# A change to a kernel

A Trainium2 kernel in raw Bass. Each change is traced through the code before it is run; then its result is given, and at the end why.

## The inputs

From the reference program:

~~~python
kernel_name = 'mk_dlrm_tower_d1_rec_r8_f79c23'
~~~

The reference program's inputs, by name, type and shape:

~~~text
r_dense_features: float32 [2048, 128]
ids: int32 [2048, 26]
tbl_0: float32 [1000, 128]
tbl_1: float32 [12500, 128]
tbl_2: float32 [1000, 128]
tbl_3: float32 [125000, 128]
tbl_4: float32 [1250, 128]
tbl_5: float32 [1000, 128]
tbl_6: float32 [12500, 128]
tbl_7: float32 [12500, 128]
tbl_8: float32 [1000, 128]
tbl_9: float32 [1250, 128]
tbl_10: float32 [1250, 128]
tbl_11: float32 [1000, 128]
tbl_12: float32 [1000, 128]
tbl_13: float32 [1250, 128]
tbl_14: float32 [12500, 128]
tbl_15: float32 [1000, 128]
tbl_16: float32 [12500, 128]
tbl_17: float32 [1000, 128]
tbl_18: float32 [12500, 128]
tbl_19: float32 [12500, 128]
tbl_20: float32 [1000, 128]
tbl_21: float32 [1000, 128]
tbl_22: float32 [1250, 128]
tbl_23: float32 [1000, 128]
tbl_24: float32 [1250, 128]
tbl_25: float32 [1000, 128]
W_top1: float32 [607, 512]
b_top1: float32 [512]
W_top2: float32 [512, 256]
b_top2: float32 [256]
W_top3: float32 [256, 1]
~~~

## The kernel

This version passes the check below. Lines that stand in the diff are not repeated here, as marked.

~~~python
import numpy as np
import concourse.bass as bass
# ... lines 3 to 27 stand in the diff
        pairs += [(r, s) for r in range(r0, r0 + BAND) for s in range(r0 + BAND - 1, SIDE)]
    pairs.append((SIDE - 1, SIDE - 1))
    for i in range(BAND - 1):
        pairs += [(r0 + i, s) for r0 in range(0, SIDE - 1, BAND) for s in range(r0 + i, r0 + BAND - 1)]
    return pairs
def pair_rows():
    rows = []
    for r, s in pair_list():
        a, b = sorted((ORDER[r], ORDER[s + 1]))
        rows.append(DIM + a * FEATURES - a * (a + 1) // 2 + (b - a - 1))
    assert len(set(rows)) == PAIRS
    return rows
def dlrm_tower(nc, dense, ids_gathered, ids_looked_up, tables, w1_dense, w1_pairs, b1, w2, b2, w3, out):
    fp32, fp32r = mybir.dt.float32, mybir.dt.float32r
    i32, i16, u32 = mybir.dt.int32, mybir.dt.int16, mybir.dt.uint32
    ALU, ACT = mybir.AluOpType, mybir.ActivationFunctionType
# ... lines 44 to 187 stand in the diff
        zeroed, const_ready = sem("zeroed"), sem("const_ready")
        hot_used = sem("hot_used")
        embeds_done = sem("embeds_done")
# ... lines 191 to 199 stand in the diff
        h2_ready = sem("h2_ready")
        y_ready = sem("y_ready")
        w_high = sem("w_high")
        stage_zeroed, w1_sum = sem("stage_zeroed"), sem("w1_sum")
        mix_zeroed = sem("mix_zeroed")
        table_low = sem("table_low")
        hot_ready = sem("hot_ready")
        turn_done = sem("turn_done")
        dense_low = sem("dense_low")
        z_low = sem("z_low")
        h1_low = sem("h1_low")
        w_low = sem("w_low")
        block = ctx.enter_context(nc.Block())
        def wait(engine, semaphore, count):
            if count > 0:
                engine.wait_ge(semaphore, count)
        def run(parts):
# ... lines 217 to 275 stand in the diff
                    .then_inc(lids_in[k % LIDS], 16)
            def drow(t):
                use = GROUP_NO[t, len(GROUP[t]) - 1]
                wait(sp, embeds_done, use - ROW_SLOTS + 1)
                sp.dma_start(rows[:, use % ROW_SLOTS, len(GROUP[t][-1]) - 1, :], dense[t * TILE:(t + 1) * TILE, :]) \
                    .then_inc(dense_in[t % 2], 16)
            def weights_load():
                sp.dma_start(w1_stage[:, 0, :], w1_pairs[0:128, :]).then_inc(weights_in, 16)
                sp.dma_start(w1_stage[:, 1, :], w1_pairs[128:256, :]).then_inc(weights_in, 16)
                sp.wait_ge(stage_zeroed, 1)
                sp.dma_start(w1_stage[0:KCH[2], 2, :], w1_pairs[256:PAIRS, :]).then_inc(weights_in, 16)
                sp.dma_start(w1_stage[:, 3, :], w1_dense[0:DIM, :]).then_inc(weights_in, 16)
                sp.dma_start(w1_stage[:, 4, :], w1_dense[DIM:2 * DIM, :]).then_inc(weights_in, 16)
                sp.dma_start(w2_stage[:, :, :], w2.rearrange("(c p) n -> p c n", p=128)).then_inc(weights_in, 16)
                sp.dma_start(w3_sb[:, :], w3).then_inc(weights_in, 16)
                sp.dma_start(b1_sb[:, :], b1).then_inc(weights_in, 16)
                sp.dma_start(b2_sb[:, :], b2).then_inc(weights_in, 16)
            sp.dma_start(gather_ids[:, 0, :], ids_gathered[:, 0, :]).then_inc(first_ids_in, 16)
            run({"load": load, "lids": load_lids, "drow": drow, "weights_load": weights_load})
        @block.gpsimd
        def _(pool):
            pool.memset(ident[:, :], 0.0).then_inc(zeroed, 1)
            pool.iota(row_number_i[:, :], pattern=[[1, CHUNKS]], base=0, channel_multiplier=CHUNKS) \
                .then_inc(zeroed, 1)
            pool.wait_ge(zeroed, 2)
# ... lines 301 to 312 stand in the diff
                    for q, f in enumerate(group):
                        if f < FEATURES - 1:
                            g = f - FEWEST
                            pool.indirect_dma_start(
                                out=rows[:, use % ROW_SLOTS, q, :], out_offset=None, in_=tables[GATHERED[g]],
                                in_offset=bass.IndirectOffsetOnAxis(ap=gather_ids[:, t, g:g + 1], axis=0),
                            ).then_inc(rows_in[use % ROW_SLOTS], 16)
        def rows_landed(use):
            return 16 * sum(len([f for f in GROUP[t][e] if f < FEATURES - 1])
                            for t, e in GROUP_USES[use % ROW_SLOTS:use + 1:ROW_SLOTS])
# ... lines 323 to 347 stand in the diff
                pe.wait_ge(rows_in[n % ROW_SLOTS], rows_landed(n))
                if e == len(GROUP[t]) - 1:
                    pe.wait_ge(dense_in[t % 2], 16 * (t // 2 + 1))
                wait_emb_bank(pe, use)
# ... lines 352 to 397 stand in the diff
                    pe.matmul(bank, w1l[0:k, c, cols], high, start=False, stop=False)
                    last = pe.matmul(bank, w1h[0:k, c, cols], low, start=False, stop=(c == 2))
# ... lines 400 to 492 stand in the diff
            def z(u, c):
# ... lines 494 to 510 stand in the diff
                act.wait_ge(mlp_full, mlp_use[use] + 1)
# ... lines 512 to 520 stand in the diff
                    act.wait_ge(w1_sum, 1)
                if j < 4:
                    act.activation(w1h[:, j, :], w1_stage[:, j, :], ACT.Copy).then_inc(w_high, 1)
# ... lines 524 to 545 stand in the diff
            def embed(t, e):
                if e < len(GROUP[t]) - 1:
                    return
                use, n = ("embed", t, e), len(GROUP[t][e])
                dve.wait_ge(emb_placed, placed[use])
# ... lines 551 to 567 stand in the diff
                    dve.wait_ge(weights_in, 16 * 9)
                    dve.tensor_tensor(w1_stage[:, 3, :], w1_stage[:, 3, :], w1_stage[:, 4, :], ALU.add) \
                        .then_inc(w1_sum, 1)
                dve.wait_ge(w_high, j + 1)
                if j < 4:
                    dve.tensor_tensor(w1l[:, j, :], w1_stage[:, j, :], w1h[:, j, :].bitcast(fp32), ALU.subtract) \
                        .then_inc(w_low, 1)
                else:
                    half = slice(2 * (j - 4), 2 * (j - 4) + 2)
                    dve.tensor_tensor(w2l[:, half, :], w2_stage[:, half, :], w2h[:, half, :].bitcast(fp32),
                                      ALU.subtract).then_inc(w_low, 1)
            dve.memset(w1_stage[:, 2, :], 0.0).then_inc(stage_zeroed, 1)
# ... lines 580 to 586 stand in the diff
    ids = np.asarray(inputs["ids"])
    w1 = np.asarray(inputs["W_top1"])
    low_ids = np.ascontiguousarray(ids[:, LOOKED_UP].T).view(np.int16)[:, 0::2]
    arrays = {
        "dense": np.ascontiguousarray(inputs["r_dense_features"]),
        "ids_gathered": np.ascontiguousarray(ids[:, GATHERED].reshape(-1, 128, len(GATHERED)).transpose(1, 0, 2)),
        "ids_looked_up": np.ascontiguousarray(low_ids),
        "w1_dense": np.ascontiguousarray(np.concatenate([w1[:DIM], w1[DIM + PAIRS:]])),
        "w1_pairs": np.ascontiguousarray(w1[pair_rows()]),
        "b1": np.ascontiguousarray(np.asarray(inputs["b_top1"]).reshape(-1, 128).T),
        "w2": np.ascontiguousarray(inputs["W_top2"]),
        "b2": np.ascontiguousarray(np.asarray(inputs["b_top2"]).reshape(-1, 128).T),
        "w3": np.ascontiguousarray(np.asarray(inputs["W_top3"]).reshape(-1, 128).T),
    }
    for t in range(TABLES):
        table = np.asarray(inputs[f"tbl_{t}"])
        fill = 1024 - VOCAB[t] if t in LOOKED_UP else 0
        arrays[f"table{t}"] = np.ascontiguousarray(np.pad(table, ((0, fill), (0, 0))))
    nc = bacc.Bacc("TRN2", target_bir_lowering=False, num_devices=1, dynamic_dma_scratch_size=4096)
    ap = {name: nc.dram_tensor(name, a.shape, mybir.dt.from_np(a.dtype), kind="ExternalInput").ap()
          for name, a in arrays.items()}
    out = nc.dram_tensor("y", (BATCH, 1), mybir.dt.float32, kind="ExternalOutput").ap()
    dlrm_tower(nc, ap["dense"], ap["ids_gathered"], ap["ids_looked_up"],
               [ap[f"table{t}"] for t in range(TABLES)], ap["w1_dense"], ap["w1_pairs"],
               ap["b1"], ap["w2"], ap["b2"], ap["w3"], out)
    return run_bass_kernel_spmd(nc, [arrays], core_ids=[0]).results[0]["y"]
~~~

## The check

Each version is built for the chip and then run in the instruction-level simulator with its race detector on. The run must end, and the outputs must be finite and agree with the reference within bounds. A version can fail by a data race, a semaphore race, a deadlock, NaN or inf, wrong values, a read of memory that it has not written, or a refusal by the build. The simulator fills memory that was never written with NaN and refuses most reads of bytes that still belong to an earlier tile.

## Change 1, to the kernel above

~~~diff
--- before.py
+++ after.py
@@ -3,25 +3,19 @@
 from concourse import mybir
 from contextlib import ExitStack
 BATCH, DIM, TABLES = 2048, 128, 26
-AT = {"high": 0.1, "low": 0.0, "wload": -0.626, "hots": 0.001, "g0": 0.053, "g1": 0.352, "gs": 0.159,
-      "gb": 0.083, "turn": 0.06, "pairs": 0.072, "w0": 0.108, "ws": 0.049, "z0": 0.854, "uz0": 0.574,
-      "uz1": 0.9, "l1o": 0.111, "l1s": 0.03, "l2o": 0.289, "l2s": 0.059, "l3o": 0.05, "ul1o": 0.125,
-      "ul1s": 0.045, "ul2o": 0.074, "ul2s": 0.086, "ul3o": 0.173, "look": 0.026, "em": -0.398, "em1": -0.035,
-      "es": 0.341, "e0": -0.333, "e1": 0.074, "e2": 0.653, "e3": 1.083, "ug0": 0.009, "ug1": 0.358,
-      "z6": 0.862, "em14": 0.034, "em15": -0.06, "upairs": 0.127}
 VOCAB = [1000, 12500, 1000, 125000, 1250, 1000, 12500, 12500, 1000, 1250, 1250, 1000, 1000, 1250,
          12500, 1000, 12500, 1000, 12500, 12500, 1000, 1000, 1250, 1000, 1250, 1000]
 FEATURES = TABLES + 1
 PAIRS = FEATURES * (FEATURES - 1) // 2
 HIDDEN1, HIDDEN2 = 512, 256
-BLOCK_LOOKUPS = [10] * 6 + [11] * 2
+BLOCK_LOOKUPS = [11] * 4
 LOOKUPS, FEWEST = max(BLOCK_LOOKUPS), min(BLOCK_LOOKUPS)
 LOOKED_UP = [t for t in range(TABLES) if VOCAB[t] == 1000][:LOOKUPS]
 ORDER = [t + 1 for t in LOOKED_UP] + [t + 1 for t in range(TABLES) if t not in LOOKED_UP] + [0]
 GATHERED = [f - 1 for f in ORDER[FEWEST:-1]]
 SIDE = FEATURES - 1
 BAND = 5
-BLOCK = 256
+BLOCK = 512
 def pair_list():
     pairs = []
     for r0 in range(0, SIDE - 1, BAND):
@@ -44,144 +38,152 @@
     TILE = 128
     TILES = BATCH // TILE
     BLOCKS = BATCH // BLOCK
-    UNITS = [(t, 2) for t in range(0, TILES - 2, 2)] + [(TILES - 2, 1), (TILES - 1, 1)]
-    UNIT_OF = {t + i: u for u, (t, n) in enumerate(UNITS) for i in range(n)}
+    IN_BLOCK = BLOCK // TILE
+    UNITS = [(t, 2) for t in range(0, TILES, 2)]
     def grouped(features):
         n = -(-len(features) // 4)
         return [features[len(features) * e // n:len(features) * (e + 1) // n] for e in range(n)]
-    GROUP = [grouped(list(range(BLOCK_LOOKUPS[t * TILE // BLOCK], FEATURES))) for t in range(TILES)]
+    GROUP = [grouped(list(range(BLOCK_LOOKUPS[t // IN_BLOCK], FEATURES))) for t in range(TILES)]
     GROUP_USES = [(t, e) for t in range(TILES) for e in range(len(GROUP[t]))]
     GROUP_NO = {use: n for n, use in enumerate(GROUP_USES)}
-    ROW_SLOTS = 7
+    ROW_SLOTS = 5
     WARM_UP = 22
     CHUNKS = 8
     HALF = 16
-    BURSTS = 2
     KCH = [128, 128, PAIRS - 256, DIM]
     N1, N2 = HIDDEN1 // 128, HIDDEN2 // 128
-    HOTS = 8
-    RAW, LIDS = 6, 4
+    HOTS = 6
+    LIDS = 2
     LOOKS = [(b, i) for b in range(BLOCKS) for i in range(BLOCK_LOOKUPS[b])]
-    ACT_CHUNKS = (3, 7)
     timed = []
     def at(time, *step):
         timed.append((time, len(timed), step))
+    FIRST, LENGTH, GROUP_TIME = 90.0, 84.0, 5.0
+    def begins(b):
+        return 3.0 if b == 0 else 3.0 + FIRST + LENGTH * (b - 1)
+    def ends(b):
+        return begins(b) + (FIRST if b == 0 else LENGTH)
     def look_time(k, h):
         b, i = LOOKS[k]
-        return b - 1 + (i + h / 2) / BLOCK_LOOKUPS[b] + (AT["look"] if b else 0.0)
+        if b == 0:
+            return 9.0 + 4.5 * (i + h / 2)
+        return begins(b) + 0.6 + 6.4 * (i + h / 2)
     def embed_time(t, e):
-        return ((AT["e0"], AT["e1"], AT["e2"], AT["e3"])[t] if t < 4 else t / 2 + AT["em"]) + AT["es"] * e / len(GROUP[t]) + (AT["em1"] if t % 2 else 0.0) + (
-            AT["em14"] if t == TILES - 2 else AT["em15"] if t == TILES - 1 else 0.0)
+        g = GROUP_NO[t, e] - GROUP_NO[t // IN_BLOCK * IN_BLOCK, 0]
+        return begins(t // IN_BLOCK) + GROUP_TIME * (g + 1) + 2.9
     for i in range(LOOKUPS):
-        at(-1.6 + 0.1 * i if i >= RAW else -2.0 + i / 100, "load", i)
-        at(-1.1 + 0.1 * i - AT["high"] if i >= 2 else -1.5 + i / 100, "high", i)
-        at(-1.1 + 0.1 * i + AT["low"] if i >= 2 else -1.35 + 0.05 * i, "low", i)
-    at(AT["wload"], "weights_load")
+        at(-20 + i, "load", i)
+        at(-8 + 0.1 * i if i < 2 else look_time(i - 2, 1) - 0.1, "high", i)
+        at(-7 + 0.1 * i if i < 2 else look_time(i - 2, 1) + 0.1, "low", i)
+    at(-5, "weights_load")
     for k in range(len(LOOKS)):
-        at(look_time(k - LIDS, 1) + 0.002 if k >= LIDS else -2.005 + k / 100, "lids", k)
+        at(look_time(k - LIDS, 1) + 2.0 if k >= LIDS else -30 + k, "lids", k)
+        at(look_time(k - 1, 1) + 0.02 if k else -6.5, "hots", k, 0)
+        at(look_time(k, 0) + 0.02 if k else -6.4, "hots", k, 1)
         for h in range(2):
-            at(look_time(k - 1, h) + AT["hots"] if k >= 1 else -1.4 + h / 50, "hots", k, h)
             at(look_time(k, h), "look", k, h)
+        at(look_time(k, 1) + 0.01, "look_out", k)
     for t in range(TILES):
         for e in range(len(GROUP[t])):
             at(embed_time(t, e), "embed", t, e)
         before = GROUP_NO[t, len(GROUP[t]) - 1] - ROW_SLOTS
-        at(embed_time(*GROUP_USES[before]) + 0.001 if before >= 0 else -1.9, "drow", t)
-        begin = t // 2 + (AT["g1"] if t % 2 else AT["g0"])
-        if t >= TILES - 2:
-            begin = t // 2 + (AT["ug1"] if t % 2 else AT["ug0"])
-        for n in (2 * t, 2 * t + 1):
-            for h in range(BURSTS):
-                at(begin + AT["gs"] * (n % 2) + AT["gb"] * h, "gram", n, h)
-            at(begin + AT["gs"] * (n % 2) + AT["gb"] * (BURSTS - 1), "gram_out", n)
-        at(begin + AT["gs"] + AT["gb"] * (BURSTS - 1) + AT["turn"], "turn", t)
-        at(begin + AT["gs"] + AT["gb"] * (BURSTS - 1) + AT["turn"] + AT["pairs" if t < TILES - 1 else "upairs"], "pairs", t)
+        at(embed_time(*GROUP_USES[before]) + 0.1 if before >= 0 else -3, "drow", t)
+    for b in range(BLOCKS):
+        first = b * IN_BLOCK
+        last_rows = embed_time(first + IN_BLOCK - 1, len(GROUP[first]) - 1)
+        at(last_rows - 4.6, "gram", first)
+        at(last_rows - 2.8, "gram", first + 1)
+        at(last_rows - 0.4, "gram", first + 2)
+        at(last_rows + 0.4, "gram", first + 3)
+        at(last_rows - 2.7, "turn", first)
+        at(last_rows - 0.3, "turn", first + 1)
+        at(last_rows + 1.1, "turn", first + 2)
+        at(last_rows + 1.2, "turn", first + 3)
+        at(last_rows + 1.15, "pairs", first)
+        at(last_rows + 1.25, "pairs", first + 1)
+        after = ends(b)
+        at(after + 2.0, "pairs", first + 2)
+        at(after + 2.1, "pairs", first + 3)
+        u = first // 2
+        if b < BLOCKS - 1:
+            plan = [(0.3, 5.0, 2.5, 19.0, 3.0, 27.0), (29.0, 33.0, 3.0, 47.0, 3.0, 55.0)]
+        else:
+            plan = [(0.3, 2.5, 1.5, 9.2, 1.5, 13.0), (8.8, 12.2, 1.5, 18.5, 1.5, 22.0)]
+        for v, (z_at, l1_at, l1_step, l2_at, l2_step, l3_at) in enumerate(plan):
+            for c in range(2):
+                at(after + z_at + 0.1 * c, "z", u + v, c)
+            for n in range(N1):
+                at(after + l1_at + l1_step * n, "l1", u + v, n)
+            for n in range(N2):
+                at(after + l2_at + l2_step * n, "l2", u + v, n)
+            at(after + l3_at, "l3", u + v)
     for j in range(6):
-        at(AT["w0"] + AT["ws"] * j, "weights", j)
-    for u, (t, count) in enumerate(UNITS):
-        if count == 2:
-            begin, x = t // 2 + (AT["z0"] if t < TILES - 4 else AT["z6"]), ""
-        else:
-            begin, x = t // 2 + (AT["uz1"] if t % 2 else AT["uz0"]), "u"
-        for c in range(2):
-            at(begin + 0.02 * c, "z", u, c)
-            at(begin + 0.02 * c, "z_out", u, c)
-        for n in range(N1):
-            at(begin + AT[x + "l1o"] + AT[x + "l1s"] * n, "l1", u, n)
-            at(begin + AT[x + "l1o"] + AT[x + "l1s"] * n, "h1_out", u, n)
-        begin += AT[x + "l1o"] + AT[x + "l1s"] * 3
-        for n in range(N2):
-            at(begin + AT[x + "l2o"] + AT[x + "l2s"] * n, "l2", u, n)
-        at(begin + AT[x + "l3o"] + AT[x + "l2o"] + AT[x + "l2s"], "l3", u)
+        at(58 + 2 * j, "weights", j)
     STEPS = [step for _, _, step in sorted(timed)]
-    def pair_of_looks(k):
-        first = k - LOOKS[k][1] % 2
-        return first, min(first + 1, k - LOOKS[k][1] + len([1 for b, _ in LOOKS if b == LOOKS[k][0]]) - 1)
+    STEP_NO = {step: i for i, step in enumerate(STEPS)}
     emb_bank_of, emb_before = {}, {}
-    last_step = [None] * 3
-    through = [-3, -2, -1]
+    last_step, through = [None] * 3, [-3, -2, -1]
     for now, s in enumerate(STEPS):
-        if s[0] == "embed" or (s[0] == "look" and s[2] == 0 and pair_of_looks(s[1])[0] == s[1]):
+        if s[0] == "embed" or (s[0] == "look" and s[2] == 0):
             i = through.index(min(through))
-            assert through[i] < now
             emb_bank_of[s], emb_before[s] = i, last_step[i]
-            last_step[i] = s if s[0] == "embed" else ("look", pair_of_looks(s[1])[1], 1)
-            through[i] = STEPS.index(last_step[i])
+            last_step[i] = s
+            through[i] = now if s[0] == "embed" else STEP_NO["look_out", s[1]]
+    placed = {s: i + 1 for i, s in enumerate(s for s in STEPS if s[0] in ("embed", "look_out"))}
     mlp_uses = [s for s in STEPS if s[0] in ("z", "l1", "l2", "l3")]
     mlp_use = {s: i for i, s in enumerate(mlp_uses)}
-    placed = {s: i + 1 for i, s in enumerate(s for s in STEPS if s[0] == "embed" or (
-        s[0] == "look" and s[2] == 1 and pair_of_looks(s[1])[1] == s[1]))}
-    over_raw = [s for s in placed if s[1] >= (BLOCK_LOOKUPS[0] if s[0] == "look" else 2)][0]
+    for u in range(2, len(UNITS)):
+        for t in (2 * u, 2 * u + 1):
+            assert STEP_NO["l1", u - 2, N1 - 1] < STEP_NO["embed", t, len(GROUP[t]) - 1]
     ctx = ExitStack()
     with ctx:
         def sb(name, shape, dt=fp32):
             return ctx.enter_context(nc.sbuf_tensor(name, shape, dt))
         def sem(name):
             return ctx.enter_context(nc.semaphore(name))
-        def banks(name, n):
-            return [ctx.enter_context(nc.psum_tensor(f"{name}{i}", [128, 512], fp32)) for i in range(n)]
+        def banks(name, n, width=1):
+            return [ctx.enter_context(nc.psum_tensor(f"{name}{i}", [128, 512 * width], fp32)) for i in range(n)]
         ident = sb("ident", [128, 128])
-        emb_at = nc.sbuf_base
-        emb = sb("emb", [128, 2 * BLOCK, FEATURES])
-        raw = nc.alloc_sbuf_tensor_at("raw", [128, RAW, CHUNKS * DIM], fp32, offset=emb_at + BLOCK * FEATURES * 4)
+        emb = sb("emb", [128, BLOCK, FEATURES])
         room_at = nc.sbuf_base
-        room = sb("room", [128, 2 * (N1 + 3) * BLOCK])
-        h1h = nc.alloc_sbuf_tensor_at("h1h", [128, N1, BLOCK], fp32r, offset=room_at)
-        h1l = nc.alloc_sbuf_tensor_at("h1l", [128, N1, BLOCK], fp32r, offset=room_at + N1 * BLOCK * 4)
-        zh_at = room_at + 2 * N1 * BLOCK * 4
-        zh = nc.alloc_sbuf_tensor_at("zh", [128, 3, BLOCK], fp32r, offset=zh_at)
-        zl = nc.alloc_sbuf_tensor_at("zl", [128, 3, BLOCK], fp32r, offset=zh_at + 3 * BLOCK * 4)
-        h2 = nc.alloc_sbuf_tensor_at("h2", [128, N2, BLOCK], fp32, offset=zh_at)
+        room = sb("room", [128, 2 * (N1 + 3) * 2 * TILE])
+        UNIT = 2 * TILE
+        h1h = nc.alloc_sbuf_tensor_at("h1h", [128, N1, UNIT], fp32r, offset=room_at)
+        h1l = nc.alloc_sbuf_tensor_at("h1l", [128, N1, UNIT], fp32r, offset=room_at + N1 * UNIT * 4)
+        zh_at = room_at + 2 * N1 * UNIT * 4
+        zh = nc.alloc_sbuf_tensor_at("zh", [128, 3, UNIT], fp32r, offset=zh_at)
+        zl = nc.alloc_sbuf_tensor_at("zl", [128, 3, UNIT], fp32r, offset=zh_at + 3 * UNIT * 4)
+        h2 = nc.alloc_sbuf_tensor_at("h2", [128, N2, UNIT], fp32, offset=zh_at)
         w1_stage = nc.alloc_sbuf_tensor_at("w1_stage", [128, 5, HIDDEN1], fp32, offset=room_at)
         w2_stage = nc.alloc_sbuf_tensor_at("w2_stage", [128, N1, HIDDEN2], fp32, offset=room_at + 5 * HIDDEN1 * 4)
+        table_at = nc.sbuf_base
+        table_hl = sb("table_hl", [128, LOOKUPS, 2, CHUNKS * DIM], fp32r)
+        raw = nc.alloc_sbuf_tensor_at("raw", [128, LOOKUPS, 2, CHUNKS * DIM], fp32, offset=table_at)
         rows = sb("rows", [128, ROW_SLOTS, 4, DIM])
-        table_hl = sb("table_hl", [128, LOOKUPS, 2, CHUNKS * DIM], fp32r)
         hot = sb("hot", [128, HOTS, BLOCK], fp32r)
         lids = sb("lids", [128, LIDS, BLOCK], i16)
-        dense_h = sb("dense_h", [128, 2, BLOCK], fp32r)
-        dense_l = sb("dense_l", [128, 2, BLOCK], fp32r)
+        dense_h = sb("dense_h", [128, 2, UNIT], fp32r)
+        dense_l = sb("dense_l", [128, 2, UNIT], fp32r)
         w1h = sb("w1h", [128, 4, HIDDEN1], fp32r)
         w1l = sb("w1l", [128, 4, HIDDEN1], fp32r)
         w2h = sb("w2h", [128, N1, HIDDEN2], fp32r)
         w2l = sb("w2l", [128, N1, HIDDEN2], fp32r)
         pairs = sb("pairs", [128, 2, PAIRS])
-        gram_sb = sb("gram_sb", [128, SIDE, 32])
-        turned = sb("turned", [128, SIDE, 32])
+        turned = sb("turned", [128, 2, SIDE, 32])
         gather_ids = sb("gather_ids", [128, TILES, len(GATHERED)], i32)
         w3_sb = sb("w3_sb", [128, N2])
         b1_sb = sb("b1_sb", [128, N1])
         b2_sb = sb("b2_sb", [128, N2])
         row_number = sb("row_number", [128, CHUNKS])
         row_number_i = sb("row_number_i", [128, CHUNKS], i32)
-        minus_row = sb("minus_row", [128, CHUNKS])
         y_rows = sb("y_rows", [128, TILE])
         emb_ps = banks("emb_ps", 3)
-        mix_ps = banks("mix_ps", 2)
-        mlp_ps = banks("mlp_ps", 3)
+        mix_ps = banks("mix_ps", 2, width=2)
+        mlp_ps = banks("mlp_ps", 1)
         first_ids_in, ids_in = sem("first_ids_in"), sem("ids_in")
         rows_in = [sem(f"rows_in{s}") for s in range(ROW_SLOTS)]
         dense_in = [sem(f"dense_in{s}") for s in range(2)]
-        raw_in = [sem(f"raw_in{s}") for s in range(RAW)]
+        raw_in = [sem(f"raw_in{i}") for i in range(LOOKUPS)]
         lids_in = [sem(f"lids_in{s}") for s in range(LIDS)]
         weights_in = sem("weights_in")
         y_out = sem("y_out")
@@ -191,9 +193,7 @@
         grams_done = sem("grams_done")
         mlp_full = sem("mlp_full")
         table_high = sem("table_high")
-        apart, hot_by_act = sem("apart"), sem("hot_by_act")
         emb_placed = sem("emb_placed")
-        gram_out = sem("gram_out")
         pairs_done = sem("pairs_done")
         z_high = sem("z_high")
         h1_high = sem("h1_high")
@@ -217,59 +217,55 @@
             for what, *n in STEPS:
                 if what in parts:
                     parts[what](*n)
-        def by_scalar(n):
-            return CHUNKS <= n < CHUNKS * BLOCK_LOOKUPS[0] and n % CHUNKS in ACT_CHUNKS
-        def hots_by(scalar, n):
-            return sum(by_scalar(m) == scalar for m in range(n))
         def emb_bank(use):
             return emb_ps[emb_bank_of[use]]
         def mlp_bank(use):
-            return mlp_ps[mlp_use[use] % 3]
+            i = mlp_use[use] % 3
+            return mlp_ps[0] if i == 0 else mix_ps[1][:, 512 * (i - 1):512 * i]
         def wait_emb_bank(engine, use):
             before = emb_before[use]
             if before is not None:
                 what, n, e = before
-                if what == "embed" and e == len(GROUP[n]) - 1:
+                if what == "look":
+                    engine.wait_ge(emb_placed, placed["look_out", n])
+                elif e == len(GROUP[n]) - 1:
                     engine.wait_ge(dense_low, n + 1)
                 else:
                     engine.wait_ge(emb_placed, placed[before])
+        def wait_mlp_use(engine, n):
+            what, u, *n = mlp_uses[n]
+            if what == "z":
+                engine.wait_ge(z_low, 2 * u + n[0] + 1)
+            elif what == "l1":
+                engine.wait_ge(h1_low, N1 * u + n[0] + 1)
+            elif what == "l2":
+                engine.wait_ge(h2_ready, N2 * u + n[0] + 1)
+            else:
+                engine.wait_ge(y_ready, u + 1)
+        def turned_before(step):
+            return max([t + 1 for t in range(1, TILES, 2) if STEP_NO["gram", t] < STEP_NO[step]], default=0)
         def wait_mlp_bank(engine, use):
             if mlp_use[use] >= 3:
-                what, u, *n = mlp_uses[mlp_use[use] - 3]
-                if what == "z":
-                    engine.wait_ge(z_low, 2 * u + n[0] + 1)
-                elif what == "l1":
-                    engine.wait_ge(h1_low, N1 * u + n[0] + 1)
-                elif what == "l2":
-                    engine.wait_ge(h2_ready, N2 * u + n[0] + 1)
-                else:
-                    engine.wait_ge(y_ready, u + 1)
+                wait_mlp_use(engine, mlp_use[use] - 3)
+            if mlp_use[use] % 3:
+                wait(engine, turn_done, turned_before(use))
         def samples(t):
-            return slice(t % 4 * TILE, t % 4 * TILE + TILE)
+            return slice(t % IN_BLOCK * TILE, t % IN_BLOCK * TILE + TILE)
         def dense_part(dense_x, t):
             return dense_x[:, t // 2 % 2, t % 2 * TILE:t % 2 * TILE + TILE]
-        def wide(u):
-            return TILE * UNITS[u][1]
-        def own(u):
-            t, count = UNITS[u]
-            return slice(t % 2 * TILE, t % 2 * TILE + TILE * count)
-        def dense_of(dense_x, u):
-            return dense_x[:, UNITS[u][0] // 2 % 2, own(u)]
-        def z_part(z_x, bank, u, c):
+        def z_part(z_x, bank, c):
             if c == 0:
-                return z_x[:, 0:2, own(u)], bank[:, :].rearrange("p (c s) -> p c s", c=2)[:, :, 0:wide(u)]
-            return z_x[0:KCH[2], 2, own(u)], bank[0:KCH[2], 0:wide(u)]
+                return z_x[:, 0:2, :], bank[:, :].rearrange("p (c s) -> p c s", c=2)
+            return z_x[0:KCH[2], 2, :], bank[0:KCH[2], 0:UNIT]
         @block.sync
         def _(sp):
             def load(i):
-                wait(sp, table_low, i - RAW + 1)
-                sp.dma_start(raw[:, i % RAW, :], tables[LOOKED_UP[i]].rearrange("(p c) d -> p (c d)", c=CHUNKS)) \
-                    .then_inc(raw_in[i % RAW], 16)
+                sp.dma_start(raw[:, i, 1, :], tables[LOOKED_UP[i]].rearrange("(p c) d -> p (c d)", c=CHUNKS)) \
+                    .then_inc(raw_in[i], 16)
                 if i == 2:
                     sp.dma_start(gather_ids[:, 1:TILES, :], ids_gathered[:, 1:TILES, :]).then_inc(ids_in, 16)
             def load_lids(k):
-                wait(sp, hot_ready, hots_by(False, CHUNKS * (k - LIDS + 1)))
-                wait(sp, hot_by_act, hots_by(True, CHUNKS * (k - LIDS + 1)))
+                wait(sp, hot_ready, CHUNKS * (k - LIDS + 1))
                 b, i = LOOKS[k]
                 sp.dma_start(lids[:, k % LIDS, :],
                              ids_looked_up[i:i + 1, b * BLOCK:(b + 1) * BLOCK].to_broadcast([128, BLOCK])) \
@@ -301,12 +297,12 @@
             pool.affine_select(out=ident[:, :], in_=ident[:, :], compare_op=ALU.not_equal, fill=1.0,
                                base=0, pattern=[[-1, 128]], channel_multiplier=1).then_inc(const_ready, 1)
             pool.tensor_copy(row_number[:, :], row_number_i[:, :]).then_inc(const_ready, 1)
-            pool.wait_ge(const_ready, 2)
-            pool.tensor_scalar(minus_row[:, :], row_number[:, :], -1.0, None, ALU.mult).then_inc(const_ready, 1)
             pool.wait_ge(first_ids_in, 16)
             for t in range(TILES):
                 if t == 1:
                     pool.wait_ge(ids_in, 16)
+                if t % IN_BLOCK == 0:
+                    wait(pool, grams_done, t)
                 for e, group in enumerate(GROUP[t]):
                     use = GROUP_NO[t, e]
                     wait(pool, embeds_done, use - ROW_SLOTS + 1)
@@ -323,25 +319,18 @@
         @block.tensor
         def _(pe):
             def look(k, h):
-                first, _ = pair_of_looks(k)
-                use, i = ("look", first, 0), LOOKS[k][1]
-                bank = emb_bank(use)[:, BLOCK * (k - first):BLOCK * (k - first) + BLOCK]
+                use, i = ("look", k, 0), LOOKS[k][1]
+                bank = emb_bank(use)
                 if h == 0:
-                    if k == first:
-                        wait_emb_bank(pe, use)
-                    if k < BLOCK_LOOKUPS[0]:
+                    wait_emb_bank(pe, use)
+                    if k < LOOKUPS:
                         pe.wait_ge(table_low, k + 1)
-                    elif k == BLOCK_LOOKUPS[0]:
-                        pe.wait_ge(table_low, LOOKUPS)
                 for c in range(h * CHUNKS // 2, (h + 1) * CHUNKS // 2):
                     n = k * CHUNKS + c
-                    if by_scalar(n):
-                        pe.wait_ge(hot_by_act, hots_by(True, n + 1))
-                    else:
-                        pe.wait_ge(hot_ready, hots_by(False, n + 1))
+                    pe.wait_ge(hot_ready, n + 1)
                     cols = slice(DIM * c, DIM * c + DIM)
-                    pe.matmul(bank, table_hl[:, i, 0, cols], hot[:, n % HOTS, :], start=(c == 0), stop=False)
-                    pe.matmul(bank, table_hl[:, i, 1, cols], hot[:, n % HOTS, :],
+                    pe.matmul(bank[:, :], table_hl[:, i, 0, cols], hot[:, n % HOTS, :], start=(c == 0), stop=False)
+                    pe.matmul(bank[:, :], table_hl[:, i, 1, cols], hot[:, n % HOTS, :],
                               start=False, stop=(c == CHUNKS - 1)).then_inc(hot_used, 1)
             def embed(t, e):
                 use, n = ("embed", t, e), GROUP_NO[t, e]
@@ -352,46 +341,49 @@
                 for q in range(len(GROUP[t][e])):
                     last = pe.transpose(emb_bank(use)[:, 128 * q:128 * q + 128], rows[:, n % ROW_SLOTS, q, :], ident[:, :])
                 last.then_inc(embeds_done, 1)
-            def gram(n, h):
-                t, side = n // 2, n % 2
-                bank = mix_ps[n % 2]
-                if h == 0 and side == 0:
-                    b = t // 2
-                    pe.wait_ge(emb_placed, max(
-                        [placed["look", pair_of_looks(k)[1], 1] for k in range(len(LOOKS)) if LOOKS[k][0] == b] +
-                        [placed["embed", t, e] for e in range(len(GROUP[t]))]))
-                if h == 0:
-                    wait(pe, gram_out, n - 1)
-                for q in range(h * HALF // BURSTS, (h + 1) * HALF // BURSTS):
-                    for j in range(4):
-                        s = t % 4 * TILE + 32 * j + HALF * side + q
-                        last = pe.matmul(bank[32 * j:32 * j + SIDE, SIDE * q:SIDE * q + SIDE],
-                                         emb[:, s, 1:FEATURES], emb[:, s, 0:SIDE], start=True, stop=True)
-                if h == BURSTS - 1:
-                    last.then_inc(grams_done, 1)
+            def gram(t):
+                b = t // IN_BLOCK
+                pe.wait_ge(emb_placed, max(
+                    [placed["look_out", k] for k in range(len(LOOKS)) if LOOKS[k][0] == b] +
+                    [placed["embed", t, e] for e in range(len(GROUP[t]))]))
+                wait(pe, turn_done, t - 1)
+                if t % 2:
+                    for n in range(mlp_count_before("gram", t))[-3:]:
+                        if n % 3:
+                            wait_mlp_use(pe, n)
+                for side in range(2):
+                    for q in range(HALF):
+                        for j in range(4):
+                            s = t % IN_BLOCK * TILE + 32 * j + HALF * side + q
+                            col = 512 * side + SIDE * q
+                            last = pe.matmul(mix_ps[t % 2][32 * j:32 * j + SIDE, col:col + SIDE],
+                                             emb[:, s, 1:FEATURES], emb[:, s, 0:SIDE], start=True, stop=True)
+                last.then_inc(grams_done, 1)
+            def mlp_count_before(*step):
+                return len([s for s in mlp_uses if STEP_NO[s] < STEP_NO[step]])
             def z(u, c):
                 use = ("z", u, c)
                 if c == 0:
-                    pe.wait_ge(pairs_done, sum(UNITS[u]))
+                    pe.wait_ge(pairs_done, 2 * u + 2)
                 wait_mlp_bank(pe, use)
                 for d in ((0, 1), (2,))[c]:
-                    for t in range(UNITS[u][1]):
-                        at_col = BLOCK * (d % 2) + TILE * t
+                    for t in range(2):
+                        at_col = UNIT * (d % 2) + TILE * t
                         last = pe.transpose(mlp_bank(use)[0:KCH[d], at_col:at_col + TILE],
-                                            pairs[:, (UNITS[u][0] + t) % 2, 128 * d:128 * d + KCH[d]], ident[:, :])
+                                            pairs[:, t, 128 * d:128 * d + KCH[d]], ident[:, :])
                 last.then_inc(mlp_full, 1)
             def l1(u, n):
                 use = ("l1", u, n)
-                bank, cols = mlp_bank(use)[:, 0:wide(u)], slice(128 * n, 128 * n + 128)
+                bank, cols = mlp_bank(use)[:, 0:UNIT], slice(128 * n, 128 * n + 128)
                 if u == 0 and n == 0:
                     pe.wait_ge(w_low, 6)
                 wait_mlp_bank(pe, use)
                 for c in (3, 0, 1, 2):
                     if c == 3:
-                        high, low = dense_of(dense_h, u), dense_of(dense_l, u)
-                        pe.wait_ge(dense_low, sum(UNITS[u]))
+                        high, low = dense_h[:, u % 2, :], dense_l[:, u % 2, :]
+                        pe.wait_ge(dense_low, 2 * u + 2)
                     else:
-                        high, low = zh[0:KCH[c], c, own(u)], zl[0:KCH[c], c, own(u)]
+                        high, low = zh[0:KCH[c], c, :], zl[0:KCH[c], c, :]
                         pe.wait_ge(z_low, 2 * u + c // 2 + 1)
                     k = KCH[c]
                     pe.matmul(bank, w1h[0:k, c, cols], high, start=(c == 3), stop=False)
@@ -400,93 +392,63 @@
                 last.then_inc(mlp_full, 1)
             def l2(u, n):
                 use = ("l2", u, n)
-                bank, cols = mlp_bank(use)[:, 0:wide(u)], slice(128 * n, 128 * n + 128)
+                bank, cols = mlp_bank(use)[:, 0:UNIT], slice(128 * n, 128 * n + 128)
                 wait_mlp_bank(pe, use)
                 for c in range(N1):
                     pe.wait_ge(h1_low, N1 * u + c + 1)
-                    pe.matmul(bank, w2h[:, c, cols], h1h[:, c, own(u)], start=(c == 0), stop=False)
-                    pe.matmul(bank, w2l[:, c, cols], h1h[:, c, own(u)], start=False, stop=False)
-                    last = pe.matmul(bank, w2h[:, c, cols], h1l[:, c, own(u)], start=False, stop=(c == N1 - 1))
+                    pe.matmul(bank, w2h[:, c, cols], h1h[:, c, :], start=(c == 0), stop=False)
+                    pe.matmul(bank, w2l[:, c, cols], h1h[:, c, :], start=False, stop=False)
+                    last = pe.matmul(bank, w2h[:, c, cols], h1l[:, c, :], start=False, stop=(c == N1 - 1))
                 last.then_inc(mlp_full, 1)
             def l3(u):
                 use = ("l3", u)
                 wait_mlp_bank(pe, use)
                 pe.wait_ge(h2_ready, N2 * (u + 1))
                 for c in range(N2):
-                    for t in range(UNITS[u][1]):
+                    for t in range(2):
                         last = pe.matmul(mlp_bank(use)[32 * t:32 * t + 1, 0:TILE], w3_sb[:, c:c + 1],
-                                         h2[:, c, own(u)][:, TILE * t:TILE * t + TILE], start=(c == 0), stop=(c == N2 - 1))
+                                         h2[:, c, TILE * t:TILE * t + TILE], start=(c == 0), stop=(c == N2 - 1))
                 last.then_inc(mlp_full, 1)
             pe.wait_ge(const_ready, 2)
             pe.wait_ge(mix_zeroed, 2)
             for _ in range(WARM_UP):
-                pe.matmul(mlp_ps[2][:, 0:128], ident[:, :], ident[:, :], start=True, stop=True)
+                pe.matmul(mlp_ps[0][:, 0:128], ident[:, :], ident[:, :], start=True, stop=True)
             run({"look": look, "embed": embed, "gram": gram, "z": z, "l1": l1, "l2": l2, "l3": l3})
         @block.scalar
         def _(act):
             def high(i):
-                act.wait_ge(raw_in[i % RAW], 16 * (i // RAW + 1))
-                act.activation(table_hl[:, i, 0, :], raw[:, i % RAW, :], ACT.Copy).then_inc(table_high, 1)
-            def hots(k, h):
-                for c in range(h * CHUNKS // 2, (h + 1) * CHUNKS // 2):
-                    n = k * CHUNKS + c
-                    if not by_scalar(n):
-                        continue
-                    made = hots_by(True, n)
-                    act.wait_ge(lids_in[k % LIDS], 16 * (k // LIDS + 1))
-                    wait(act, hot_used, n - HOTS + 1)
-                    if made == 0:
-                        act.wait_ge(const_ready, 3)
-                    act.activation(hot[:, n % HOTS, :], lids[:, k % LIDS, :], ACT.Abs,
-                                   bias=minus_row[:, c:c + 1]).then_inc(apart, 1)
-                    act.wait_ge(apart, made + 1)
-                    act.activation(hot[:, n % HOTS, :], hot[:, n % HOTS, :].bitcast(fp32), ACT.Relu, scale=-1.0, bias=1.0) \
-                        .then_inc(hot_by_act, 1)
-            def place(step, to, bank):
-                if step == over_raw:
-                    act.wait_ge(table_low, LOOKUPS)
-                act.activation(to, bank, ACT.Copy).then_inc(emb_placed, 1)
-            def look(k, h):
-                first, last = pair_of_looks(k)
-                if h == 0 or k < last:
-                    return
-                n, i, half = last - first + 1, LOOKS[first][1], LOOKS[k][0] % 2 * BLOCK
+                act.wait_ge(raw_in[i], 16)
+                act.activation(table_hl[:, i, 0, :], raw[:, i, 1, :], ACT.Copy).then_inc(table_high, 1)
+            def look_out(k):
+                b, i = LOOKS[k]
                 act.wait_ge(hot_used, CHUNKS * (k + 1))
-                place(("look", k, 1), emb[:, half:half + BLOCK, i:i + n],
-                      emb_bank(("look", first, 0))[:, 0:BLOCK * n].rearrange("p (k s) -> p s k", k=n))
+                act.activation(emb[:, :, i], emb_bank(("look", k, 0))[:, :], ACT.Copy).then_inc(emb_placed, 1)
             def embed(t, e):
                 use = ("embed", t, e)
                 bank, n, first = emb_bank(use), len(GROUP[t][e]), GROUP[t][e][0]
                 act.wait_ge(embeds_done, GROUP_NO[t, e] + 1)
                 if e == len(GROUP[t]) - 1:
                     act.activation(dense_part(dense_h, t), bank[:, 128 * n - 128:128 * n], ACT.Copy)
-                place(use, emb[:, samples(t), first:first + n],
-                      bank[:, 0:128 * n].rearrange("p (k s) -> p s k", k=n))
-            def gram(n):
-                t, side = n // 2, n % 2
-                act.wait_ge(grams_done, n + 1)
-                if side == 0:
-                    wait(act, turn_done, t)
-                act.activation(gram_sb[:, :, HALF * side:HALF * side + HALF].rearrange("p r q -> p q r"),
-                               mix_ps[n % 2][:, 0:SIDE * HALF].rearrange("p (q r) -> p q r", r=SIDE), ACT.Copy) \
-                    .then_inc(gram_out, 1)
+                act.activation(emb[:, samples(t), first:first + n],
+                               bank[:, 0:128 * n].rearrange("p (k s) -> p s k", k=n), ACT.Copy).then_inc(emb_placed, 1)
             def pair_copies(t):
                 act.wait_ge(turn_done, t + 1)
                 if t >= 2:
-                    act.wait_ge(mlp_full, mlp_use["z", UNIT_OF[t - 2], 1] + 1)
-                col = 0
+                    act.wait_ge(mlp_full, mlp_use["z", t // 2 - 1, 1] + 1)
+                slot, col = t % 2, 0
                 for r0 in range(0, SIDE - 1, BAND):
                     wide = SIDE - (r0 + BAND - 1)
-                    act.activation(pairs[:, t % 2, col:col + BAND * wide].rearrange("p (r s) -> p r s", r=BAND),
-                                   turned[:, r0:r0 + BAND, r0 + BAND - 1:SIDE], ACT.Copy)
+                    act.activation(pairs[:, slot, col:col + BAND * wide].rearrange("p (r s) -> p r s", r=BAND),
+                                   turned[:, slot, r0:r0 + BAND, r0 + BAND - 1:SIDE], ACT.Copy)
                     col += BAND * wide
-                act.activation(pairs[:, t % 2, col:col + 1], turned[:, SIDE - 1, SIDE - 1:SIDE], ACT.Copy)
+                act.activation(pairs[:, slot, col:col + 1], turned[:, slot, SIDE - 1, SIDE - 1:SIDE], ACT.Copy)
                 col += 1
                 for i in range(BAND - 1):
                     wide = BAND - 1 - i
                     last = act.activation(
-                        pairs[:, t % 2, col:col + BAND * wide].rearrange("p (k s) -> p k s", k=BAND),
-                        bass.AP(turned, 33 * i, [[SIDE * 32, 128], [33 * BAND, BAND], [1, wide]]), ACT.Copy)
+                        pairs[:, slot, col:col + BAND * wide].rearrange("p (k s) -> p k s", k=BAND),
+                        bass.AP(turned, slot * SIDE * 32 + 33 * i, [[2 * SIDE * 32, 128], [33 * BAND, BAND], [1, wide]]),
+                        ACT.Copy)
                     col += BAND * wide
                 assert col == PAIRS
                 last.then_inc(pairs_done, 1)
@@ -494,17 +456,17 @@
                 act.wait_ge(mlp_full, mlp_use["z", u, c] + 1)
                 if u == 0 and c == 0:
                     act.wait_ge(w_low, 6)
-                high, bank = z_part(zh, mlp_bank(("z", u, c)), u, c)
+                high, bank = z_part(zh, mlp_bank(("z", u, c)), c)
                 act.activation(high, bank, ACT.Copy).then_inc(z_high, 1)
             def l1(u, n):
-                bank = mlp_bank(("l1", u, n))[:, 0:wide(u)]
+                bank = mlp_bank(("l1", u, n))[:, 0:UNIT]
                 act.wait_ge(mlp_full, mlp_use["l1", u, n] + 1)
-                act.activation(h1h[:, n, own(u)], bank, ACT.Relu, bias=b1_sb[:, n:n + 1])
+                act.activation(h1h[:, n, :], bank, ACT.Relu, bias=b1_sb[:, n:n + 1])
                 act.activation(bank, bank, ACT.Relu, bias=b1_sb[:, n:n + 1]).then_inc(h1_high, 1)
             def l2(u, n):
                 use = ("l2", u, n)
                 act.wait_ge(mlp_full, mlp_use[use] + 1)
-                act.activation(h2[:, n, own(u)], mlp_bank(use)[:, 0:wide(u)], ACT.Relu,
+                act.activation(h2[:, n, :], mlp_bank(use)[:, 0:UNIT], ACT.Relu,
                                bias=b2_sb[:, n:n + 1]).then_inc(h2_ready, 1)
             def l3(u):
                 use = ("l3", u)
@@ -512,9 +474,8 @@
                 wait(act, y_out, 16 * u)
                 act.activation(y_rows[:, :], mlp_bank(use)[:, 0:TILE], ACT.Copy).then_inc(y_ready, 1)
                 act.wait_ge(y_ready, u + 1)
-                first, count = UNITS[u]
-                act.dma_start(out[first * TILE:(first + count) * TILE, :].rearrange("(t s) o -> t (s o)", t=count),
-                              y_rows[0:32 * count:32, :]).then_inc(y_out, 16)
+                act.dma_start(out[2 * u * TILE:(2 * u + 2) * TILE, :].rearrange("(t s) o -> t (s o)", t=2),
+                              y_rows[0:64:32, :]).then_inc(y_out, 16)
             def weights(j):
                 act.wait_ge(weights_in, 16 * 9)
                 if j == 3:
@@ -524,22 +485,20 @@
                 else:
                     half = slice(2 * (j - 4), 2 * (j - 4) + 2)
                     act.activation(w2h[:, half, :], w2_stage[:, half, :], ACT.Copy).then_inc(w_high, 1)
-            run({"high": high, "hots": hots, "look": look, "embed": embed, "gram_out": gram, "pairs": pair_copies, "z_out": z,
-                 "h1_out": l1, "l2": l2, "l3": l3, "weights": weights})
+            run({"high": high, "look_out": look_out, "embed": embed, "pairs": pair_copies, "z": z,
+                 "l1": l1, "l2": l2, "l3": l3, "weights": weights})
             act.wait_ge(y_out, 16 * len(UNITS))
         @block.vector
         def _(dve):
             def low(i):
                 dve.wait_ge(table_high, i + 1)
-                dve.tensor_tensor(table_hl[:, i, 1, :], raw[:, i % RAW, :], table_hl[:, i, 0, :].bitcast(fp32),
+                dve.tensor_tensor(table_hl[:, i, 1, :], raw[:, i, 1, :], table_hl[:, i, 0, :].bitcast(fp32),
                                   ALU.subtract).then_inc(table_low, 1)
             def hots(k, h):
                 if h == 0:
                     dve.wait_ge(lids_in[k % LIDS], 16 * (k // LIDS + 1))
                 for c in range(h * CHUNKS // 2, (h + 1) * CHUNKS // 2):
                     n = k * CHUNKS + c
-                    if by_scalar(n):
-                        continue
                     wait(dve, hot_used, n - HOTS + 1)
                     dve.tensor_scalar(hot[:, n % HOTS, :], lids[:, k % LIDS, :],
                                       row_number[:, c:c + 1], None, ALU.is_equal).then_inc(hot_ready, 1)
@@ -551,17 +510,19 @@
                 dve.tensor_tensor(dense_part(dense_l, t), emb_bank(use)[:, 128 * n - 128:128 * n],
                                   dense_part(dense_h, t).bitcast(fp32), ALU.subtract).then_inc(dense_low, 1)
             def turn(t):
-                dve.wait_ge(gram_out, 2 * t + 2)
-                wait(dve, pairs_done, t)
-                dve.transpose(turned[:, :, :].bitcast(u32), gram_sb[:, :, :].bitcast(u32)).then_inc(turn_done, 1)
+                dve.wait_ge(grams_done, t + 1)
+                wait(dve, pairs_done, t - 1)
+                grams = mix_ps[t % 2][:, :].rearrange("p (h x) -> p h x", h=2)[:, :, 0:SIDE * HALF]
+                dve.transpose(turned[:, t % 2, :, :].rearrange("p r (h q) -> p r h q", h=2).bitcast(u32),
+                              grams.rearrange("p h (q r) -> p r h q", r=SIDE).bitcast(u32)).then_inc(turn_done, 1)
             def z(u, c):
                 dve.wait_ge(z_high, 2 * u + c + 1)
-                low, bank = z_part(zl, mlp_bank(("z", u, c)), u, c)
-                dve.tensor_tensor(low, bank, z_part(zh, mlp_bank(("z", u, c)), u, c)[0].bitcast(fp32), ALU.subtract) \
+                low, bank = z_part(zl, mlp_bank(("z", u, c)), c)
+                dve.tensor_tensor(low, bank, z_part(zh, mlp_bank(("z", u, c)), c)[0].bitcast(fp32), ALU.subtract) \
                     .then_inc(z_low, 1)
             def l1(u, n):
                 dve.wait_ge(h1_high, N1 * u + n + 1)
-                dve.tensor_tensor(h1l[:, n, own(u)], mlp_bank(("l1", u, n))[:, 0:wide(u)], h1h[:, n, own(u)].bitcast(fp32),
+                dve.tensor_tensor(h1l[:, n, :], mlp_bank(("l1", u, n))[:, 0:UNIT], h1h[:, n, :].bitcast(fp32),
                                   ALU.subtract).then_inc(h1_low, 1)
             def weights(j):
                 if j == 0:
@@ -580,7 +541,7 @@
             for bank in mix_ps:
                 dve.memset(bank[:, :], 0.0).then_inc(mix_zeroed, 1)
             dve.wait_ge(const_ready, 2)
-            run({"low": low, "hots": hots, "embed": embed, "turn": turn, "z_out": z, "h1_out": l1, "weights": weights})
+            run({"low": low, "hots": hots, "embed": embed, "turn": turn, "z": z, "l1": l1, "weights": weights})
 def kernel(**inputs):
     import concourse.bacc as bacc
     from concourse.bass_utils import run_bass_kernel_spmd
~~~

### Trace

1. Diff hunks in order.
   - Constants: `AT` is removed, `BLOCK_LOOKUPS = [11] * 4`, and `BLOCK = 512`, which gives 4 blocks of 4 tiles.
   - Schedule: `UNITS` becomes eight pairs of tiles, `ROW_SLOTS` 5, `HOTS` 6, `LIDS` 2, with new step times, `look_out` steps and an assert.
   - Memory: `emb` holds one block, `room` is unchanged in bytes, `raw` overlays `table_hl`, `turned` gets two slots, and `gram_sb` and `minus_row` go. PSUM is 3 + 2*2 + 1 banks.
   - Semaphores: `apart`, `hot_by_act` and `gram_out` go.
   - Helpers: `mlp_bank` takes two banks from `mix_ps[1]`. New waits are `wait_mlp_use` and `turned_before`. `own(u)` and `wide(u)` go.
   - SP and Pool: loads go to `raw[:, i, 1, :]`, and Pool waits for `grams_done` at each block.
   - PE: `look` fills a whole bank, `gram` takes a whole tile, and `z`, `l1`, `l2` and `l3` use full units.
   - ACT: no hots and no gram copy; it gains `look_out`. DVE makes all hots, and `turn` reads PSUM.

2. Does SBUF fit?
   - 512 (ident) + 55296 (emb) + 14336 (room) + 90112 (table_hl) + 10240 (rows) = 170496.
   - + 12288 (hot) + 2048 (lids) + 4096 (dense) + 16384 (w1) + 8192 (w2) = 213504.
   - + 2808 (pairs) + 6656 (turned) + 960 (gather_ids) + 608 (small ones) = 224536.
   - The Trainium skill gives 224 KiB = 229376 active; less the 4096 of scratch asked for, 225280 remains. The old sum is 224632, so the new one is smaller. PSUM takes exactly 8 banks. Space closes.

3. Lookup tables. `VOCAB` has twelve entries of 1000, so 11 exist. ACT `high(i)` reads half 1 and writes half 0. DVE `low(i)` waits for `table_high` i+1 and writes half 1 over its own input with the same pattern. Each table has its own semaphore and half, so nothing is reused.

4. Hots. n = 0..5 need no wait, and n = 6 waits for `hot_used` 1. DVE may stall in `hots(0, 1)` until PE `look(0, 0)`, which needs `table_low` 1; `low(0)` is at -7, before `hots` at -6.5 and -6.4. `hots(1, 0)` reaches n = 11, waiting for `hot_used` 6, supplied by `look(0, 1)`. `lids` for k = 2 waits for `hot_ready` 8, the end of k = 0. No cycle.

5. Can `look_out` of block b+1 overwrite `emb` under the grams of block b? The last gram is at begins+83.3, while the next block's first look is at ends+0.6. `look_out` waits for `hot_used`, raised by a matmul after that gram on PE. The Trainium skill says matmuls complete in program order. Embeds sit behind the same PE order, and Pool also waits for `grams_done` 4, 8, 12. This closes.

6. Grams and turns. `gram(t)` waits for `turn_done` t-1, so turn t-2 has read that pair of banks. In block 0, `last_rows` is 85.9: gram(2) is at 85.5 and turn(0) at 83.2; gram(3) is at 86.3 and turn(1) at 85.6. turn(2) waits for `pairs_done` 1, from pairs(0) at 87.05, which needs only turn_done 1. turn(3) waits for pairs(1), which needs turn_done 2. No cycle. Each 32-element block of the transpose is (h q) for one r, so output partition 32j + 16h + q is the sample. The memset covers partitions 26 to 31 of each quadrant. Whether the builder takes a last dimension of 16 is not printed and is left aside.

7. Shared MLP banks. A use with `mlp_use % 3` nonzero waits for the last odd turn issued before it. An odd gram waits for the consumers of the last three uses. `z` and `l1` have DVE as last consumer, `l2` and `l3` have ACT, and the waits name those. This closes.

8. `room` after `own(u)` is removed. `zh` is [128, 3, 256] at `zh_at`, and `h2` is [128, 2, 256] at the same `zh_at`. Thus `h2[:, 0, :]` is exactly `zh[:, 0, :]`, and `h2[:, 1, :]` is `zh[:, 1, :]`. Is unit u finished with `h2` before unit u+1 fills `zh`? For blocks 0 to 2 the plan puts `l3(u)` at +27.0 and `z(u+1)` at +29.3 (29.0 and 29.1 precisely: `z_at + 0.1 * c`). ACT's `z` waits for `mlp_full` of a PE transpose behind l3, so the reads of `h2` are over.

9. Last block, units 6 and 7, plan `(0.3, 2.5, 1.5, 9.2, 1.5, 13.0), (8.8, 12.2, 1.5, 18.5, 1.5, 22.0)`:
   - l1(6, 3) is at +7.0, z(7, 0) at +8.8 and z(7, 1) at +8.9.
   - l2(6, 0) is at +9.2, l2(6, 1) at +10.7, l1(7, 0) at +12.2, and l3(6) at +13.0.
   - ACT therefore writes `zh[:, 0:2, :]` for unit 7, then `act.activation(h2[:, n, :], ...)` for unit 6 over those same bytes. Only afterwards does PE l1(7, 0) read `zh[0:KCH[c], c, :]` for c = 0, 1.

10. Does any wait separate these? ACT `l2(6, 0)` waits only for `mlp_full`. PE `l2(6, 0)` waits for the bank three uses back, l1(6, 3), and for `h1_low` 28. DVE runs l1(6, 3) before z(7, 0), so that does not cover DVE's z(7, 0), which reads `zh` to form `zl`. The ACT write of `h2[:, 0, :]` and DVE's read of `zh[:, 0, :]` are unordered.

11. The PE side: l1(7, 0) waits for its bank from z(7, 1), for `dense_low` 16, and for `z_low` 15 and 16. None is `h2_ready`, so its read of `zh` is not ordered against ACT's `h2` write either. l1(7, 1) to l1(7, 3) read the same bytes, on which h2 of unit 6 then certainly stands, so values would be spoiled as well. The old code kept the last two units in different halves through `own(u)`: column 0 for tile 14, column 128 for tile 15.

12. Remaining places. `dense_h` alternates with u % 2, and the assert puts l1(u-2) before reuse; PE order covers it. `h1h` of unit 7 is written after l1(7, 0), which follows l2(6, 1) on PE, so its readers are done. The weights stage is released by `w_low` 6 before z(0). These close.

13. Weighing. Space, grams and shared banks close. The fault is the aliasing of `h2` and `zh` in the overlapped tail. It appears as unordered ACT write against DVE and PE reads of the same SBUF bytes, and the race detector meets it before any output comparison. Wrong values are the consequence behind it. The forecast is a data race.

Verdict before the run: it fails with a data race (chance of passing: 5 in 100).

### Result

The version failed with a data race.

~~~text
RaceCondition: Single-core race (core 0)
WRITE(h2_53) without proper synchronization with prior op READ(zh_51) which is DVE instruction #448, but this WRITE is only synchronized with DVE instructions through #447.
Prior Instruction I-7206 : DVE TensorTensor wait:S[z_high]>=15 out=[dt.float32r@zl_52_set:[[768, 128], [1, 512]]] in=[dt.float32@mlp_ps0_set:[[512, 128], [1, 512]], dt.float32@zh_51_set:[[768, 128], [1, 512]]] op=AluOpType.subtract  update:S[z_low]++1
Current Instruction I-6229 : ACT Activation wait:S[mlp_full]>=63 out=[dt.float32@h2_53_set:[[512, 128], [1, 256]]] in=[dt.float32@mix_ps1_set+512:[[1024, 128], [1, 256]], dt.float32@b2_sb_set:[[2, 128], [1, 1]], 1, 0] func=ActivationFunctionType.Relu  update:S[h2_ready]++1
~~~

## Trying a fix

Steps 9 and 10 found it: ACT I-6229, `l2(6, 0)` at `mlp_full` 63, writes `h2` over the `zh` that DVE I-7206, `z(7, 0)` at `z_high` 15, reads. The set-off is 8.8 in the last `plan`; SBUF has no 2048 spare bytes, so unit 7 must follow `l3(6)`.

~~~diff
--- before.py
+++ after.py
@@ -109,5 +109,5 @@
             plan = [(0.3, 5.0, 2.5, 19.0, 3.0, 27.0), (29.0, 33.0, 3.0, 47.0, 3.0, 55.0)]
         else:
-            plan = [(0.3, 2.5, 1.5, 9.2, 1.5, 13.0), (8.8, 12.2, 1.5, 18.5, 1.5, 22.0)]
+            plan = [(0.3, 2.5, 1.5, 9.2, 1.5, 13.0), (13.3, 15.5, 1.5, 22.2, 1.5, 26.0)]
         for v, (z_at, l1_at, l1_step, l2_at, l2_step, l3_at) in enumerate(plan):
             for c in range(2):
~~~

With z(7, 0) at +13.3 it becomes MLP use 63, so ACT waits for `mlp_full` 64, a PE transpose issued after `l3(6)`; all uses of unit 6's `h2` are then over. Banks and counts are derived from `STEPS`, and units 6 and 7 follow the same step order as the earlier pairs. No bytes are added. What remains is a fault after the stopping point, in the final output or the values. Chance of passing: 92 in 100.

The patched version passed the check.

The run confirms that unit 7 after `l3(6)` removes the reported race and leaves no other fault the check finds; the patched version was not run on a chip. The patch cures the fault and gives up the tail's overlap. "must follow" holds only while `h2` shares `zh`'s bytes: with `dynamic_dma_scratch_size=4096` lowered by 2048, a separate `h2` would fit by the trace's sum.

## Why change 1 failed

The rule comes from the code: `h2` and `zh` are allocated at one offset, `zh_at`, so a unit may fill `zh` only once the unit before has finished with `h2`. In the passing kernel, `own(u)` gave the last two units separate column halves.

A chip would be harmed too (not run): the Trainium skill's architecture page says engines synchronize only through semaphores. Moreover l1(7, 1) follows l3(6) on PE, which waits for `h2_ready` 14. It therefore reads unit 6's `h2` where unit 7's `zh` should stand, whatever the timing.

The trace in hindsight. Steps 8 to 10 decided it: the shared address, the tail order and the missing wait are exactly the reported pair. One number is false. Step 8 says "`z(u+1)` at +29.3"; the plan gives +29.0 and +29.1, as its own parenthesis corrects. Step 7 overstates one wait: `if n % 3` makes an odd gram wait only for the two of the last three uses that lie in `mix_ps[1]`, which are the only ones that share its banks, so its conclusion stands. The byte sums 224536 and 224632 recount correctly, as do `h1_low` 28 and `z_low` 15 and 16. Step 11's PE conflict is the same aliasing, and the patched version orders it away. Step 6 left open whether the builder takes the split transpose; the failing program reached simulation and the patched version keeps those lines, so the check accepts it.

To carry over. When a change drops per-unit column slices from buffers that share an address, check every place where the schedule starts the next unit before the previous one has finished, and find the semaphore that orders the aliased names.
